# A change to a kernel

A Trainium2 kernel in raw Bass. Each change is traced through the code before it is run; then its result is given, and at the end why.

## The inputs

From the reference program:

~~~python
kernel_name = 'mk_seq_postln_d2_jaxref_r8_374d21'
~~~

The reference program's inputs, by name, type and shape:

~~~text
L0_attn_x: float32 [32, 256, 128]
L0_attn_W_qkv: float32 [384, 128]
L0_attn_b_qkv: float32 [384]
L0_attn_W_out: float32 [128, 128]
L0_attn_b_out: float32 [128]
L0_ffn_gate_w: float32 [8, 128]
L0_ffn_w1: float32 [8, 128, 128]
L0_ffn_b1: float32 [8, 128]
L0_ffn_w2: float32 [8, 128, 128]
L0_ffn_b2: float32 [8, 128]
L0_ffn_w3: float32 [8, 128, 128]
L0_ffn_b3: float32 [8, 128]
L0_ffn_sw1: float32 [128, 128]
L0_ffn_sb1: float32 [128]
L0_ffn_sw2: float32 [128, 128]
L0_ffn_sb2: float32 [128]
L0_ffn_sw3: float32 [128, 128]
L0_ffn_sb3: float32 [128]
L1_attn_w_qkv: float32 [128, 384]
L1_attn_b_qkv: float32 [384]
L1_attn_w_out: float32 [128, 128]
L1_attn_b_out: float32 [128]
L1_attn_w_gate: float32 [128, 128]
L1_attn_b_gate: float32 [128]
L1_attn_pos_bias: float32 [44, 16]
L1_ffn_gate_w: float32 [8, 128]
L1_ffn_expert_w: float32 [8, 128, 128]
~~~

## The kernel

This version passes the check below. Parts that the changes do not touch are left out, as marked.

~~~python
import concourse.bass as bass
from concourse import mybir
from contextlib import ExitStack
import numpy as np
B, T, D = 32, 256, 128
H, HD = 16, 8
E = 8
TT = T // 128
EPS = 1e-5
N_SCALES, N_TAPS = 11, 4
OFFSETS = [(1 << j) * tau for j in range(N_SCALES) for tau in range(N_TAPS)]
SHIFTS = sorted({o for o in OFFSETS if o < T})
PAIRS = [(SHIFTS[2 * p + 1], SHIFTS[2 * p]) for p in range(len(SHIFTS) // 2)]
NP = len(PAIRS)
NS = len(SHIFTS)
PAD = max(SHIFTS)
DUP = max(sum(o == s for o in OFFSETS) for s in SHIFTS)
OOB = [i for i, o in enumerate(OFFSETS) if o >= T]
ROW_D, ROW_M = 9 * HD, 96
LAG = {"X": -1, "A1": 0, "M": 0, "A2": 1, "A3": 1, "A3n": 2, "B": 2, "B2": 3, "C1": 3, "C2": 4, "C2n": 5, "D": 5, "D2": 6}
NORMS = ("A3n", "B2", "C2n", "D2")
LAST = max(LAG.values())
# ... lines 23 to 36 stand in the diff
        for s in steps.split():
            name, _, n = s.partition("*")
            self.names += [(name, i) for i in range(int(n or 1))]
        self.per_run = len(self.names)
        self.at = 0
    def done(self, name, i=0):
        assert self.names[self.at] == (name, i), (self.names[self.at], name, i)
        self.at = (self.at + 1) % self.per_run
        return self.sem
    def count(self, e, name, i=0):
        return 0 if isinstance(e, int) and e < 0 else e * self.per_run + (self.names.index((name, i)) + 1)
def dma_count(e, per_run=1):
    return 0 if isinstance(e, int) and e < 0 else (e + 1) * (16 * per_run)
def network(nc, A, out):
# ... lines 51 to 54 left out
    with ctx:
# ... lines 56 to 61 left out
        def steps(name, s):
            return Steps(sem(name), s)
# ... lines 64 to 68 left out
        wc, bc = sb("wc", [128, 4, 128]), sb("bc", [128, 4])
        woc, boc = sb("woc", [128, 128]), sb("boc", [128, TT, 128])
        ew = sb("ew", [128, E, 128])
        ident, identb, identh = sb("ident", [128, 128]), sb("identb", [128, 128], BF), sb("identh", [128, 128], H16)
# ... lines 73 to 78 left out
        xT = sb("xT", [128, T])
        x0, x2b = sb("x0", [128, TT, D]), sb("x2b", [128, TT, D])
        x0b = x0
        qk = sb("qk", [128, 2, T])
# ... lines 83 to 89 left out
        x1, x2, x3 = (sb(f"x{n}", [128, TT, D]) for n in (1, 2, 3))
# ... lines 91 to 94 left out
        def gate_buffers(n):
            return dict(L=sb(n + "L", [128, TT, E]), mx=sb(n + "mx", [128, TT]), dl=sb(n + "dl", [128, TT, E]),
                        gt=sb(n + "gt", [128, TT * E * E]), eq=sb(n + "eq", [128, TT * E * E]),
# ... lines 98 to 101 left out
        nA, nB, nC, nD = (norm_buffers("n" + n) for n in "ABCD")
# ... lines 103 to 105 left out
        x1T = sb("x1T", [128, T])
        th, bb, wa, ub = ([sb(f"{n}{i}", [128, T]) for i in range(2)] for n in ("th", "bb", "wa", "ub"))
        h9 = sb("h9", [128, E + 1, T])
        x2T, qC, kC = sb("x2T", [128, T]), sb("qC", [128, T]), sb("kC", [128, PAD + T])
        vC, tg = sb("vC", [128, PAD + T]), sb("tg", [128, T])
        prod = sb("prod", [128, NS, T])
# ... lines 112 to 117 left out
        pv = wb
        gat = sb("gat", [128, T])
        x3T = sb("x3T", [128, T])
        xs = prod
        bS, bTU = [bank("bS0"), bank("bS1")], [bank("bTU0"), bank("bTU1"), bank("bTU2")]
        bPV, b6, b7 = bank("bPV"), bank("b6"), bank("b7")
# ... lines 124 to 132 left out
        LN = "res bn*2 ag*2 nm*2"
# ... lines 134 to 137 left out
        peA3 = steps("peA3", "out")
        peB = steps("peB", "xT lg cT ab*9 z")
        peC1 = steps("peC1", "xT qk vg sc scT wT")
        peC2 = steps("peC2", "out")
        peD = steps("peD", "xT lg cT y")
        actA1 = steps("actA1", "q k")
        actM = steps("actM", "mT")
        actA2 = steps("actA2", "exp*16")
        actB = steps("actB", "xT ge cT ab*18")
        actC1 = steps("actC1", "xT q k v g exp wT")
        actD = steps("actD", "xT ge cT")
        dveA1 = steps("dveA1", "hi rest v mid lo max*16")
        dveM = steps("dveM", "neg")
        dveA3 = steps("dveA3", "rec num " + LN)
        dveBg = steps("dveBg", GATE)
# ... lines 153 to 160 stand in the diff
        poolA3 = steps("poolA3", "xbo")
        poolB = steps("poolB", "h*9")
        poolC1 = steps("poolC1", "prod*8")
        poolC2 = steps("poolC2", "xb add*2")
        poolD = steps("poolD", "xs*4")
# ... lines 166 to 172 left out
        consts = [(wqk0, "wqk0"), (wv0, "wv0"), (wo0, "wo0"), (bqk0, "bqk0"), (gw0, "gw0"), (gw1, "gw1"),
                  (w13, "w13"), (w2, "w2"), (b1, "b1"), (b3, "b3"), (b2, "b2"), (wc, "wc"), (bc, "bc"), (woc, "woc"),
                  (ew, "ew"), (ident, "ident"), (identh, "identh"), (dist, "dist"),
# ... lines 176 to 202 left out
        def _(sp):
# ... lines 204 to 215 left out
            def one(t, par, key):
                r = stages(t)
                for g in range(SLOTS):
# ... lines 219 to 223 left out
                            sp.wait_ge(dveA3.sem, dveA3.count(e - 1, "res"))
                            sp.dma_start(x0[:], x_rows[:, bass.ds(e * TT, TT), :]).then_inc(ld_x, 16)
                    if g == 2 and (e := r["A1"]) is not None:
# ... lines 227 to 231 left out
                        sp.wait_ge(peA2.sem, peA2.count(e - 2, "ST", 15))
# ... lines 233 to 239 left out
                    if g == 8:
                        for st, dg, dr, st_s, ld_s, act, used in (("B", gB, d_cB, st_cB, ld_cB, actB, (dveB, "wu", 16)),
                                                                  ("D", gD, d_cD, st_cD, ld_cD, actD, (poolD, "xs", 3))):
                            if (e := r[st]) is not None:
                                sp.wait_ge(ld_s, dma_count(e - 1))
                                sp.wait_ge(act.sem, act.count(e, "cT"))
                                for tt in range(TT):
                                    sp.dma_start(dr[tt], dg["cT"][64 * tt:64 * tt + E, :]).then_inc(st_s, 16)
                        for st, dg, dr, st_s, ld_s, act, used in (("B", gB, d_cB, st_cB, ld_cB, actB, (dveB, "wu", 16)),
                                                                  ("D", gD, d_cD, st_cD, ld_cD, actD, (poolD, "xs", 3))):
                            if (e := r[st]) is not None:
                                sp.wait_ge(st_s, dma_count(e, TT))
                                sp.wait_ge(used[0].sem, used[0].count(e - 1, used[1], used[2]))
                                sp.dma_start(dg["cb"][:].rearrange("p a b n -> p (a b n)"),
                                             bass.AP(dr.tensor, 0, [[0, 128], [1, TT * E * 128]])).then_inc(ld_s, 16)
                    if g == 14 and (e := r["C1"]) is not None:
                        sp.wait_ge(ld_w, dma_count(e - 1, N_W))
# ... lines 257 to 268 stand in the diff
                        sp.wait_ge(dveDn.sem, dveDn.count(e, "nm", 1))
                        sp.dma_start(out_rows[:, bass.ds(e * TT, TT), :], xout[:]).then_inc(st_out, 16)
            passes(sp, one)
            sp.wait_ge(st_out, dma_count(B - 1))
        @block.tensor
        def _(pe):
            mm = nc.tensor.matmul
# ... lines 276 to 279 left out
            def take(bank_no, now, t):
                if last[bank_no]:
                    st, s, name, i, when = last[bank_no]
                    pe.wait_ge(s.sem, s.count(when - LAG[st], name, i))
                last[bank_no] = (*now, t)
            def one(t, par, key):
# ... lines 286 to 293 left out
                for g in range(SLOTS):
                    if g == 0 and (e := r["A1"]) is not None:
                        take(6, ("A1", actA1, "k", 0), t)
                        pe.wait_ge(ld_xT, dma_count(e))
                        mm(b6[:, 0:T], wqk0[:, 0, :], xT[:], start=True, stop=True)
                        mm(b6[:, T:2 * T], wqk0[:, 1, :], xT[:], start=True, stop=True).then_inc(peA1.done("qk"), 1)
                    if g == 0 and (e := r["A1"]) is not None:
                        take(7, ("A1", dveA1, "v", 0), t)
                        for tt in range(TT):
# ... lines 303 to 340 stand in the diff
                                take(bn, (st, act, "cT", 0), t)
                                pe.wait_ge(dg.sem, dg.count(e, "c"))
                                nc.tensor.transpose(bk[:, 0:128], gb["c"][:].rearrange("p a b -> p (a b)"),
                                                    ident[:]).then_inc(s.done("cT"), 1)
                    if g in ST_SLOT and (e := r["A2"]) is not None:
                        for k in ST_SLOT[g]:
# ... lines 347 to 349 left out
                            take(turn_bank("ST", k), ("A2", actA2, "exp", k), t)
# ... lines 351 to 377 left out
                    if g == 1 and (e := r["D2"]) is not None:
                        take(6, ("D2", dveDn, "res", 0), t)
                        for tt in range(TT):
                            for x in range(E):
                                if tt == 0 and x % 2 == 0:
                                    pe.wait_ge(poolD.sem, poolD.count(e, "xs", x // 2))
                                i = mm(b6[:, tt * 128:tt * 128 + 128], xs[:, x, tt * 128:tt * 128 + 128], ew[:, x, :],
                                       start=(x == 0), stop=(x == E - 1))
                        i.then_inc(peD.done("y"), 1)
                    if g == 2:
                        if (e := r["B2"]) is not None:
                            take(7, ("B2", dveBn, "res", 0), t)
                            pe.wait_ge(actB.sem, actB.count(e, "cT"))
                            for tt in range(TT):
                                mm(b7[:, tt * 128:tt * 128 + 128], gB["cT"][:], b2[:, tt, :], start=True, stop=False)
                                for n in range(E + 1):
                                    if tt == 0:
                                        pe.wait_ge(poolB.sem, poolB.count(e, "h", n))
# ... lines 396 to 404 stand in the diff
                        i.then_inc(peC2.done("out"), 1)
                    if g in S_SLOT and (e := r["A1"]) is not None:
                        for k in S_SLOT[g]:
                            if k == 0:
                                pe.wait_ge(ld_stack, dma_count(e, N_STACK))
# ... lines 410 to 415 left out
                            for qt in range(TT):
                                mm(o[:, qt * T:qt * T + T], stack[par][0:ROW_M, 0, h, qt * 128:qt * 128 + 128],
# ... lines 418 to 421 left out
                    if g in AB_SLOT and (e := r["B"]) is not None:
                        for n in AB_SLOT[g]:
# ... lines 424 to 427 left out
                            mm(bAB[:, T:2 * T], w13[:, x, 1, :], x1T[:], start=True, stop=True).then_inc(peB.done("ab", n), 1)
                    if g == 10 and (e := r["C1"]) is not None:
                        take(7, ("C1", dveC1, "sc", 1), t)
                        pe.wait_ge(poolC1.sem, poolC1.count(e, "prod", 7))
                        for s in range(2):
                            for o2 in range(2):
                                for j in range(4):
                                    i = mm(b7[32 * j:32 * j + 32, s * T:s * T + T], hsum[:, o2, :],
                                           prod[:, 2 * (4 * s + j) + o2, :], start=(s == 0 and o2 == 0), stop=o2 == 1,
                                           skip_group_check=True)
                        i.then_inc(peC1.done("sc"), 1)
                    if g == 11 and (e := r["C1"]) is not None:
                        take(7, ("C1", dveC1, "sub", 0), t)
                        for tt in range(TT):
                            for s in range(2):
# ... lines 443 to 449 stand in the diff
                            for tt in range(TT):
# ... lines 451 to 457 stand in the diff
                        for s in range(2):
                            for tt in range(TT):
# ... lines 460 to 466 stand in the diff
                        for tt in range(TT):
                            i = nc.tensor.transpose(o[0:H, tt * 128:tt * 128 + 128], mneg[:, tt, :], identb[:])
                        i.then_inc(peM.done("mT"), 1)
            passes(pe, one)
        @block.scalar
        def _(act):
            act.wait_ge(ld_const, 16 * N_CONST)
            q_scale = HD ** -0.5
            nc.scalar.mul(bqk0[:, 0:1], bqk0[:, 0:1], q_scale).then_inc(setup_act, 1)
            nc.scalar.mul(b3[:], b3[:], 0.5).then_inc(setup_act, 1)
            nc.scalar.mul(bc[:, 0:1], bc[:, 0:1], q_scale).then_inc(setup_act, 1)
            nc.scalar.mul(bc[:, 3:4], bc[:, 3:4], 0.5).then_inc(setup_act, 1)
# ... lines 479 to 487 left out
            def one(t, par, key):
                r = stages(t)
                odd = 1 - par
                act_f = nc.scalar.activation
                for g in range(SLOTS):
                    if g == 0 and (e := r["A1"]) is not None:
                        act.wait_ge(peA1.sem, peA1.count(e, "qk"))
                        act.wait_ge(dveA1.sem, dveA1.count(e - 1, "lo"))
# ... lines 496 to 531 stand in the diff
                                act.wait_ge(st_cB if st == "B" else st_cD, dma_count(e - 1, TT))
                                if used:
                                    act.wait_ge(used[0].sem, used[0].count(e - 1, used[1]))
                                nc.scalar.copy(gb["cT"][:], bk[:, 0:128]).then_inc(s.done("cT"), 1)
                    if g in ST_SLOT and (e := r["A2"]) is not None:
                        for k in ST_SLOT[g]:
# ... lines 538 to 542 left out
                            act_f(P[k % 8][:].rearrange("p a b -> p (a b)"), bTU[turn_bank("ST", k)][:], ACT.Exp).then_inc(actA2.done("exp", k), 1)
                    if g in AB_SLOT and (e := r["B"]) is not None:
                        for n in AB_SLOT[g]:
                            x = expert(n)
                            act.wait_ge(peB.sem, peB.count(e, "ab", n))
                            if n >= 2:
                                act.wait_ge(dveB.sem, dveB.count(e, "wu", 2 * n - 3))
                            else:
                                act.wait_ge(dveB.sem, dveB.count(e - 1, "wu", 17))
                            bAB = bTU[turn_bank("ab", n)]
                            act_f(th[n % 2][:], bAB[:, 0:T], ACT.Tanh, bias=b1h[:, x:x + 1], scale=0.5).then_inc(actB.done("ab", 2 * n), 1)
                            act_f(bb[n % 2][:], bAB[:, T:2 * T], ACT.Identity, bias=b3[:, x:x + 1],
                                  scale=0.5).then_inc(actB.done("ab", 2 * n + 1), 1)
# ... lines 556 to 566 stand in the diff
            passes(act, one)
        @block.vector
        def _(dve):
            v = nc.vector
            for i in range(2):
                v.memset(Vz[i][:], 0.0).then_inc(setup_dve, 1)
            for z in (kC[:, 0:PAD], vC[:, 0:PAD]):
# ... lines 574 to 578 left out
            v.tensor_scalar(b1h[:], b1[:], 0.5, None, ALU.mult).then_inc(setup_dve, 1)
# ... lines 580 to 587 left out
            v.tensor_reduce(poss[:], posd[:], op=ALU.add, axis=AX.X).then_inc(setup_dve, 1)
            v.tensor_reduce(oobs[:], oobd[:], op=ALU.add, axis=AX.X).then_inc(setup_dve, 1)
            dve.wait_ge(setup_act, 9)
            v.tensor_tensor(posE[:], posE[:], posm[:], ALU.add).then_inc(setup_dve, 1)
            v.tensor_tensor(oobE[:], oobE[:], oobm[:], ALU.add).then_inc(setup_dve, 1)
            dve.wait_ge(setup_dve, SETUP_DVE)
            def moments(s, e, nb):
                dve.wait_ge(s.sem, s.count(e, "res"))
                for tt in range(TT):
                    v.bn_stats(nb["st"][:, tt, :], nb["y"][:, tt, :]).then_inc(s.done("bn", tt), 1)
                for tt in range(TT):
                    dve.wait_ge(s.sem, s.count(e, "bn", tt))
                    v.memset(nb["tick"][:, tt:tt + 1], 0.0)
                    v.bn_aggr(n_mv[:, nb["row"], tt, :], nb["st"][:, tt, :]).then_inc(s.done("ag", tt), 1)
            def inverse_roots(e, rows, parts):
                nv, ni, nr, ns = n_v[:, rows, :], n_i[:, rows, :], n_r[:, rows, :], n_s[:, rows, :]
                if 0 in parts:
                    v.tensor_scalar(nv, n_mv[:, rows, :, 1], EPS, None, ALU.add).then_inc(dveN.done("ve"), 1)
                    dve.wait_ge(dveN.sem, dveN.count(e, "ve"))
                    v.tensor_scalar(ni, nv.bitcast(I32), 1, None, ALU.logical_shift_right).then_inc(dveN.done("sh"), 1)
                    dve.wait_ge(dveN.sem, dveN.count(e, "sh"))
                    v.tensor_scalar(nr.bitcast(I32), ni, -1.0, float(0x5F3759DF), ALU.mult,
                                    ALU.add).then_inc(dveN.done("mg"), 1)
                for n in range(3):
                    if n + 1 in parts:
                        dve.wait_ge(dveN.sem, dveN.count(e, "nt", 3 * n - 1) if n else dveN.count(e, "mg"))
                        v.tensor_tensor(ns, nr, nr, ALU.mult).then_inc(dveN.done("nt", 3 * n), 1)
                        dve.wait_ge(dveN.sem, dveN.count(e, "nt", 3 * n))
                        v.scalar_tensor_tensor(ns, ns, -0.5, nv, ALU.mult, ALU.mult).then_inc(dveN.done("nt", 3 * n + 1), 1)
                        dve.wait_ge(dveN.sem, dveN.count(e, "nt", 3 * n + 1))
                        v.scalar_tensor_tensor(nr, ns, 1.5, nr, ALU.add, ALU.mult).then_inc(dveN.done("nt", 3 * n + 2), 1)
# ... lines 619 to 638 left out
                    v.tensor_tensor(o[0], lj, li, ALU.is_gt).then_inc(s.done("gt"), 1)
# ... lines 640 to 645 left out
                    v.tensor_tensor(gb["gt"][:], gb["gt"][:], gb["eq"][:], ALU.add).then_inc(s.done("add"), 1)
                for s, e, gb, bk, p in both:
                    dve.wait_ge(s.sem, s.count(e, "add"))
# ... lines 649 to 668 left out
            def one(t, par, key):
                r = stages(t)
                odd = 1 - par
                for g in range(SLOTS):
                    if g == 0 and (e := r["A1"]) is not None:
                        dve.wait_ge(actA1.sem, actA1.count(e, "k"))
                        dve.wait_ge(st_parts, dma_count(e - 1, 2))
                        v.tensor_copy(parts[:, :, 0, :], qk[:]).then_inc(dveA1.done("hi"), 1)
                    if g == 0 and (e := r["A1"]) is not None:
                        dve.wait_ge(dveA1.sem, dveA1.count(e, "hi"))
                        v.tensor_tensor(rest[:], qk[:], parts[:, :, 0, :], ALU.subtract).then_inc(dveA1.done("rest"), 1)
# ... lines 680 to 682 left out
                        v.tensor_tensor(o, b7[:, 0:T].rearrange("p (a r d) -> p a r d", r=4, d=HD),
                                        bv0[:].rearrange("p t c -> p (t c)").rearrange("p (a r d) -> p a r d", r=4, d=HD),
                                        ALU.add).then_inc(dveA1.done("v"), 1)
# ... lines 686 to 691 left out
                    if g in PV_SLOT and (e := r["C2"]) is not None:
                        for n in PV_SLOT[g]:
                            if n == 0:
                                dve.wait_ge(ld_w, dma_count(e, N_W))
                                dve.wait_ge(actC1.sem, actC1.count(e, "v"))
# ... lines 697 to 709 stand in the diff
                        v.tensor_tensor(nA["y"][:].rearrange("p t c -> p (t c)"), b6[:, 0:T],
                                        x0b[:].rearrange("p t c -> p (t c)"), ALU.add).then_inc(dveA3.done("res"), 1)
                        moments(dveA3, e, nA)
                    if g == 2 and (e := r["D2"]) is not None:
                        dve.wait_ge(peD.sem, peD.count(e, "y"))
                        dve.wait_ge(dveDn.sem, dveDn.count(e - 1, "nm", 1))
# ... lines 716 to 753 stand in the diff
                            dve.wait_ge(peC1.sem, peC1.count(e - 1, "xT"))
                            normed(dveBn, nB, x2)
                        if (e := r["A3n"]) is not None:
                            dve.wait_ge(peB.sem, peB.count(e - 1, "xT"))
                            normed(dveA3, nA, x1)
                        if (e := r["C2n"]) is not None:
                            dve.wait_ge(peD.sem, peD.count(e - 1, "xT"))
                            normed(dveC2n, nC, x3)
# ... lines 762 to 772 stand in the diff
                        gates_weigh(both)
                    if g in S_SLOT and (e := r["A1"]) is not None:
                        for k in S_SLOT[g]:
                            dve.wait_ge(peA1.sem, peA1.count(e, "S", k))
                            if k == 0:
# ... lines 778 to 780 left out
                    if g in AB_SLOT and (e := r["B"]) is not None:
                        for n in AB_SLOT[g]:
                            x = expert(n)
                            dve.wait_ge(actB.sem, actB.count(e, "ab", 2 * n + 1))
                            if n >= 2:
                                dve.wait_ge(poolB.sem, poolB.count(e, "h", n - 2))
                            else:
                                dve.wait_ge(poolB.sem, poolB.count(e - 1, "h", n + 7))
# ... lines 789 to 800 left out
                    if g == 10 and (e := r["C1"]) is not None:
                        dve.wait_ge(peC1.sem, peC1.count(e, "sc"))
                        dve.wait_ge(peC1.sem, peC1.count(e - 1, "scT"))
                        for s in range(2):
                            v.tensor_scalar(scs[:, s, :], b7[:, s * T:s * T + T], posE[:, s:s + 1], None,
                                            ALU.add).then_inc(dveC1.done("sc", s), 1)
                    if g == 11 and (e := r["C1"]) is not None:
                        dve.wait_ge(peC1.sem, peC1.count(e, "scT"))
# ... lines 809 to 815 left out
                        dve.wait_ge(actC1.sem, actC1.count(e - 1, "exp"))
# ... lines 817 to 819 left out
                    if g == 12 and (e := r["C1"]) is not None:
                        dve.wait_ge(actC1.sem, actC1.count(e, "exp"))
                        v.tensor_reduce(sC[:], es[:].rearrange("p t a h -> p t h a"), op=ALU.add,
                                        axis=AX.X).then_inc(dveC1.done("sum"), 1)
                        dve.wait_ge(dveC1.sem, dveC1.count(e, "sum"))
                        v.reciprocal(rC[:], sC[:]).then_inc(dveC1.done("rec"), 1)
                        dve.wait_ge(dveC1.sem, dveC1.count(e, "rec"))
# ... lines 827 to 833 stand in the diff
            passes(dve, one)
        @block.gpsimd
        def _(pool):
            tt_ = nc.gpsimd.tensor_tensor
            pool.wait_ge(ld_const, 16 * N_CONST)
            pool.wait_ge(setup_dve, SETUP_DVE)
            def one(t, par, key):
                r = stages(t)
                odd = 1 - par
                for g in range(SLOTS):
                    if g == 3:
                        if (e := r["A3"]) is not None:
                            pool.wait_ge(ld_x, dma_count(e))
                            pool.wait_ge(dveA3.sem, dveA3.count(e - 1, "res"))
                            tt_(x0b[:], x0[:], bo0[:], ALU.add).then_inc(poolA3.done("xbo"), 1)
                    if g == 5 and (e := r["C2"]) is not None:
                        for n, (a, b, w) in enumerate(((0, 8, 4), (4, 12, 4))):
                            pool.wait_ge(dveC2.sem, dveC2.count(e, "pv", 4 * n + 3))
                            tt_(pv[:, a:a + w, :], pv[:, a:a + w, :], pv[:, b:b + w, :],
                                ALU.add).then_inc(poolC2.done("add", n), 1)
                    if 7 <= g < 11 and (e := r["C1"]) is not None:
                        if g == 7:
                            pool.wait_ge(actC1.sem, actC1.count(e, "k"))
                            pool.wait_ge(peC1.sem, peC1.count(e - 1, "sc"))
                            pool.wait_ge(peD.sem, peD.count(e + LAG["C1"] - LAG["D2"], "y"))
                        for p in (2 * (g - 7), 2 * (g - 7) + 1):
                            tt_(prod[:, 2 * p:2 * p + 2, :], shifted(kC, p), qC[:].unsqueeze(1).to_broadcast([128, 2, T]),
                                ALU.mult).then_inc(poolC1.done("prod", p), 1)
                    if g == 11 and (e := r["C1"]) is not None:
# ... lines 863 to 874 stand in the diff
                            pool.wait_ge(ld_cD, dma_count(e))
                            pool.wait_ge(actD.sem, actD.count(e, "xT"))
                            pool.wait_ge(peD.sem, peD.count(e - 1, "y"))
                            if (c1 := r["C1"]) is not None:
                                pool.wait_ge(peC1.sem, peC1.count(c1, "sc"))
                        tt_(xs[:, 2 * i:2 * i + 2, :].rearrange("p x (t n) -> p x t n", t=TT),
# ... lines 881 to 886 stand in the diff
    i = np.arange(128)
    d = -slopes[:, None, None].astype(np.float64) * np.abs(i[:, None] - i[None, :])
    hi = d.astype(np.float16)
    lo = (d - hi.astype(np.float64)).astype(np.float16)
    dist = np.stack([hi, lo], 1).transpose(2, 0, 1, 3)
# ... lines 892 to 905 left out
    rows = np.zeros((ROW_M + 1 - ROW_D, 2, H, T), np.uint16)
    far = slopes[:, None].astype(np.float64) * np.abs(t - 128)
    for n, part in enumerate(three(-far)):
        rows[n, 0] = np.where(first, one, 0)
        rows[n, 1] = np.where(second, part, 0)
# ... lines 911 to 920 left out
def kernel(**inputs):
# ... lines 922 to 934 left out
    dist, rows, identb = distance_tables()
# ... lines 936 to 943 left out
    for tt in range(TT):
# ... lines 945 to 991 left out
~~~

## The check

Each version is built for the chip and then run in the instruction-level simulator with its race detector on. The run must end, and the outputs must be finite and agree with the reference within bounds. A version can fail by a data race, a semaphore race, a deadlock, NaN or inf, wrong values, a read of memory that it has not written, or a refusal by the build. The simulator fills memory that was never written with NaN and refuses most reads of bytes that still belong to an earlier tile.

## Change 1, to the kernel above

~~~diff
--- before.py
+++ after.py
@@ -23,14 +23,14 @@
 LOOP_FROM = LAST + 1
 LOOP_TO = LOOP_FROM + (B - 1 - LOOP_FROM) // 2 * 2
 SLOTS = 20
-XS_SLOT = {12: 0, 14: 1, 15: 2, 17: 3}
-AB_SLOT = {11: (0,), 13: (1,), 14: (2,), 15: (3,), 16: (4, 5), 17: (6,), 18: (7,), 19: (8,)}
-ST_SLOT = {1: (0, 1), 2: (2,), 3: (3,), 4: (4, 5), 5: (6, 7), 6: (8,), 7: (9,), 8: (10, 11), 9: (12, 13), 10: (14, 15)}
-PVM_SLOT = {5: 0, 7: 1, 9: 2, 11: 3}
-S_SLOT = {5: (0, 1), 6: (2,), 7: (3,), 8: (4,), 9: (5, 6), 10: (7, 8), 11: (9, 10), 12: (11,), 13: (12,), 14: (13,),
-          15: (14,), 16: (15,)}
+XS_SLOT = {11: 0, 13: 1, 14: 2, 15: 3}
+AB_SLOT = {g: (g - 11,) for g in range(11, 20)}
+ST_SLOT = {1: (0, 1), 2: (2,), 3: (3,), 4: (4, 5), 5: (6, 7), 7: (8, 9), 8: (10, 11), 9: (12, 13), 10: (14, 15)}
+PVM_SLOT = {6: 0, 7: 1, 9: 2, 11: 3}
+S_SLOT = {5: (0, 1), 6: (2,), 7: (3, 4), 8: (5, 6), 9: (7, 8), 10: (9, 10), 11: (11, 12), 12: (13,), 13: (14,),
+          14: (15,)}
 PV_ORDER = (0, 1, 4, 5, 2, 3, 6, 7)
-PV_SLOT = {1: (0, 1), 2: (2, 3), 3: (4, 5), 4: (6, 7)}
+PV_SLOT = {1: (0, 1, 2, 3), 2: (4, 5), 3: (6, 7)}
 class Steps:
     def __init__(self, sem, steps):
         self.sem, self.names = sem, []
@@ -153,8 +153,8 @@
         dveB = steps("dveB", "wu*18")
         dveBn = steps("dveBn", LN)
         dveC1 = steps("dveC1", "sc*2 mx m2 sub subo sum rec w")
-        dveC2 = steps("dveC2", "pv*8")
-        dveC2n = steps("dveC2n", "add*3 gt " + LN)
+        dveC2 = steps("dveC2", "pv*8 add*3 gt")
+        dveC2n = steps("dveC2n", LN)
         dveN = steps("dveN", "ve sh mg nt*9")
         dveDg = steps("dveDg", GATE)
         dveDn = steps("dveDn", LN)
@@ -257,12 +257,12 @@
                         sp.wait_ge(actC1.sem, actC1.count(e, "wT"))
                         sp.dma_start(d_w.rearrange("s p n -> p s n"), wT[:]).then_inc(st_w, 16)
                         sp.wait_ge(st_w, dma_count(e))
-                        sp.wait_ge(dveC2n.sem, dveC2n.count(e - 1, "gt"))
+                        sp.wait_ge(dveC2.sem, dveC2.count(e - 1, "gt"))
                         for d in range(HD):
                             sp.dma_start(wb[H * d:H * d + H].rearrange("p (s j) n -> p s j n", s=2),
                                          bass.AP(d_w.tensor, 0, [[T, H], [128 * T, 2], [H * T, NP], [1, T]])
                                          ).then_inc(ld_w, 16)
-                    if g == 18 and (e := r["M"]) is not None:
+                    if g == 16 and (e := r["M"]) is not None:
                         sp.wait_ge(actM.sem, actM.count(e, "mT"))
                         sp.dma_start(stack[par][ROW_M:ROW_M + 1, 0], mT[:]).then_inc(ld_m, 16)
                     if g == 6 and (e := r["D2"]) is not None:
@@ -303,38 +303,36 @@
                             i = mm(b7[:, tt * 128:tt * 128 + 128], xT[:, tt * 128:tt * 128 + 128], wv0[:],
                                    start=True, stop=True)
                         i.then_inc(peA1.done("v"), 1)
-                    if g == 6:
-                        for st, bk, bn, s, act, src, prev in (("C1", b7, 7, peC1, actC1, x2, dveBn),
-                                                              ("B", b6, 6, peB, actB, x1, dveA3),
-                                                              ("D", b6, 6, peD, actD, x3, dveC2n)):
-                            if (e := r[st]) is not None:
-                                take(bn, (st, act, "xT", 0), t)
-                                pe.wait_ge(prev.sem, prev.count(e, "nm", 1))
-                                for tt in range(TT):
-                                    i = nc.tensor.transpose(bk[:, tt * 128:tt * 128 + 128], src[:, tt, :], ident[:])
-                                i.then_inc(s.done("xT"), 1)
-                            if st == "B" and (e := r["C1"]) is not None:
-                                take(7, ("C1", actC1, "k", 0), t)
-                                pe.wait_ge(actC1.sem, actC1.count(e, "xT"))
-                                mm(b7[:, 0:T], wc[:, 0, :], x2T[:], start=True, stop=True)
-                                mm(b7[:, T:2 * T], wc[:, 1, :], x2T[:], start=True,
-                                   stop=True).then_inc(peC1.done("qk"), 1)
-                    if g == 7:
+                    if g in (7, 8):
                         for st, bk, bn, s, act, xt, gw, dg in (("B", b6, 6, peB, actB, x1T, gw0, dveBg),
                                                                ("D", b6, 6, peD, actD, x3T, gw1, dveDg)):
-                            if (e := r[st]) is not None:
+                            if g == (7 if st == "B" else 8) and (e := r[st]) is not None:
                                 take(bn, (st, dg, "cp", 0), t)
                                 pe.wait_ge(act.sem, act.count(e, "xT"))
                                 for tt in range(TT):
                                     i = mm(bk[:, tt * E:tt * E + E], xt[:, tt * 128:tt * 128 + 128], gw[:],
                                            start=True, stop=True)
                                 i.then_inc(s.done("lg"), 1)
-                            if st == "B" and (e := r["C1"]) is not None:
-                                take(7, ("C1", actC1, "g", 0), t)
-                                mm(b7[:, 0:T], wc[:, 2, :], x2T[:], start=True, stop=True)
-                                mm(b7[:, T:2 * T], wc[:, 3, :], x2T[:], start=True,
-                                   stop=True).then_inc(peC1.done("vg"), 1)
-                    if g == 9:
+                    if g == 7 and (e := r["C1"]) is not None:
+                        take(7, ("C1", actC1, "k", 0), t)
+                        pe.wait_ge(actC1.sem, actC1.count(e, "xT"))
+                        mm(b7[:, 0:T], wc[:, 0, :], x2T[:], start=True, stop=True)
+                        mm(b7[:, T:2 * T], wc[:, 1, :], x2T[:], start=True, stop=True).then_inc(peC1.done("qk"), 1)
+                    if g == 8 and (e := r["C1"]) is not None:
+                        take(7, ("C1", actC1, "g", 0), t)
+                        mm(b7[:, 0:T], wc[:, 2, :], x2T[:], start=True, stop=True)
+                        mm(b7[:, T:2 * T], wc[:, 3, :], x2T[:], start=True, stop=True).then_inc(peC1.done("vg"), 1)
+                    if g in (6, 7):
+                        for st, bk, bn, s, act, src, prev in (("B", b6, 6, peB, actB, x1, dveA3),
+                                                              ("C1", b7, 7, peC1, actC1, x2, dveBn),
+                                                              ("D", b6, 6, peD, actD, x3, dveC2n)):
+                            if g == (7 if st == "D" else 6) and (e := r[st]) is not None:
+                                take(bn, (st, act, "xT", 0), t)
+                                pe.wait_ge(prev.sem, prev.count(e, "nm", 1))
+                                for tt in range(TT):
+                                    i = nc.tensor.transpose(bk[:, tt * 128:tt * 128 + 128], src[:, tt, :], ident[:])
+                                i.then_inc(s.done("xT"), 1)
+                    if g == 10:
                         for st, bk, bn, s, act, dg, gb in (("B", b6, 6, peB, actB, dveBg, gB),
                                                            ("D", b7, 7, peD, actD, dveDg, gD)):
                             if (e := r[st]) is not None:
@@ -396,9 +394,9 @@
                                     i = mm(b7[:, tt * 128:tt * 128 + 128], h9[:, n, tt * 128:tt * 128 + 128],
                                            w2[:, expert(n), :], start=False, stop=(n == E))
                             i.then_inc(peB.done("z"), 1)
-                    if g == 8 and (e := r["C2"]) is not None:
+                    if g == 5 and (e := r["C2"]) is not None:
                         take(7, ("C2", dveC2n, "res", 0), t)
-                        pe.wait_ge(dveC2n.sem, dveC2n.count(e, "gt"))
+                        pe.wait_ge(dveC2.sem, dveC2.count(e, "gt"))
                         for tt in range(TT):
                             i = mm(b7[:, tt * 128:tt * 128 + 128], gat[:, tt * 128:tt * 128 + 128], woc[:],
                                    start=True, stop=True)
@@ -443,7 +441,7 @@
                                 i = nc.tensor.transpose(b7[:, tt * T + s * 128:tt * T + s * 128 + 128],
                                                         scs[:, s, tt * 128:tt * 128 + 128], ident[:])
                         i.then_inc(peC1.done("scT"), 1)
-                    if g == 14:
+                    if g == 12:
                         if (e := r["A3"]) is not None:
                             take(6, ("A3", dveA3, "res", 0), t)
                             pe.wait_ge(dveA3.sem, dveA3.count(e, "num"))
@@ -451,7 +449,7 @@
                                 i = mm(b6[:, tt * 128:tt * 128 + 128], attnT[:, tt * 128:tt * 128 + 128], wo0[:],
                                        start=True, stop=True)
                             i.then_inc(peA3.done("out"), 1)
-                    if g == 14 and (e := r["C1"]) is not None:
+                    if g == 13 and (e := r["C1"]) is not None:
                         take(7, ("C1", actC1, "wT", 0), t)
                         pe.wait_ge(dveC1.sem, dveC1.count(e, "w"))
                         wv = wn[:].rearrange("p t a h -> p t (a h)")
@@ -460,7 +458,7 @@
                                 i = nc.tensor.transpose(b7[:, s * T + tt * 128:s * T + tt * 128 + 128],
                                                         wv[:, tt, s * 128:s * 128 + 128], ident[:])
                         i.then_inc(peC1.done("wT"), 1)
-                    if g == 18 and (e := r["M"]) is not None:
+                    if g == 16 and (e := r["M"]) is not None:
                         take(7, ("M", actM, "mT", 0), t)
                         pe.wait_ge(dveM.sem, dveM.count(e, "neg"))
                         o = b7[:].bitcast(BF)
@@ -496,36 +494,35 @@
                         act_f(qk[:, 0, :], b6[:, 0:T], ACT.Identity, bias=bqk0[:, 0:1],
                               scale=q_scale).then_inc(actA1.done("q"), 1)
                         act_f(qk[:, 1, :], b6[:, T:2 * T], ACT.Identity, bias=bqk0[:, 1:2]).then_inc(actA1.done("k"), 1)
-                    if g == 6:
-                        if (e := r["C1"]) is not None:
-                            act.wait_ge(peC1.sem, peC1.count(e, "xT"))
-                            nc.scalar.copy(x2T[:], b7[:, 0:T]).then_inc(actC1.done("xT"), 1)
-                        if (e := r["B"]) is not None:
-                            act.wait_ge(peB.sem, peB.count(e, "xT"))
-                            act.wait_ge(peB.sem, peB.count(e - 1, "ab", 8))
-                            nc.scalar.copy(x1T[:], b6[:, 0:T]).then_inc(actB.done("xT"), 1)
-                        if (e := r["C1"]) is not None:
-                            act.wait_ge(peC1.sem, peC1.count(e, "qk"))
-                            act.wait_ge(poolC1.sem, poolC1.count(e - 1, "prod", 7))
-                            act_f(qC[:], b7[:, 0:T], ACT.Identity, bias=bc[:, 0:1], scale=q_scale).then_inc(actC1.done("q"), 1)
-                            act_f(kC[:, PAD:], b7[:, T:2 * T], ACT.Identity, bias=bc[:, 1:2]).then_inc(actC1.done("k"), 1)
-                        if (e := r["D"]) is not None:
-                            act.wait_ge(peD.sem, peD.count(e, "xT"))
-                            act.wait_ge(poolD.sem, poolD.count(e - 1, "xs", 3))
-                            nc.scalar.copy(x3T[:], b6[:, 0:T]).then_inc(actD.done("xT"), 1)
+                    if g == 6 and (e := r["B"]) is not None:
+                        act.wait_ge(peB.sem, peB.count(e, "xT"))
+                        act.wait_ge(peB.sem, peB.count(e - 1, "ab", 8))
+                        nc.scalar.copy(x1T[:], b6[:, 0:T]).then_inc(actB.done("xT"), 1)
+                    if g == 6 and (e := r["C1"]) is not None:
+                        act.wait_ge(peC1.sem, peC1.count(e, "xT"))
+                        nc.scalar.copy(x2T[:], b7[:, 0:T]).then_inc(actC1.done("xT"), 1)
                     if g == 7 and (e := r["C1"]) is not None:
+                        act.wait_ge(peC1.sem, peC1.count(e, "qk"))
+                        act.wait_ge(poolC1.sem, poolC1.count(e - 1, "prod", 7))
+                        act_f(qC[:], b7[:, 0:T], ACT.Identity, bias=bc[:, 0:1], scale=q_scale).then_inc(actC1.done("q"), 1)
+                        act_f(kC[:, PAD:], b7[:, T:2 * T], ACT.Identity, bias=bc[:, 1:2]).then_inc(actC1.done("k"), 1)
+                    if g == 7 and (e := r["D"]) is not None:
+                        act.wait_ge(peD.sem, peD.count(e, "xT"))
+                        act.wait_ge(poolD.sem, poolD.count(e - 1, "xs", 3))
+                        nc.scalar.copy(x3T[:], b6[:, 0:T]).then_inc(actD.done("xT"), 1)
+                    if g == 8 and (e := r["C1"]) is not None:
                         act.wait_ge(peC1.sem, peC1.count(e, "vg"))
                         act.wait_ge(dveC2.sem, dveC2.count(e - 1, "pv", 7))
-                        act.wait_ge(dveC2n.sem, dveC2n.count(e - 1, "gt"))
+                        act.wait_ge(dveC2.sem, dveC2.count(e - 1, "gt"))
                         act_f(vC[:, PAD:], b7[:, 0:T], ACT.Identity, bias=bc[:, 2:3]).then_inc(actC1.done("v"), 1)
                         act_f(tg[:], b7[:, T:2 * T], ACT.Tanh, bias=bc[:, 3:4], scale=0.5).then_inc(actC1.done("g"), 1)
-                    if g == 8:
+                    if g == 9:
                         for st, s, dg, gb in (("B", actB, dveBg, gB), ("D", actD, dveDg, gD)):
                             if (e := r[st]) is not None:
                                 act.wait_ge(dg.sem, dg.count(e, "sub"))
                                 act.wait_ge(dg.sem, dg.count(e - 1, "sum"))
                                 act_f(gb["ge"][:], gb["dl"][:], ACT.Exp).then_inc(s.done("ge"), 1)
-                    if g == 9:
+                    if g == 10:
                         for st, s, p, gb, bk, used in (("B", actB, peB, gB, b6, (peB, "z")), ("D", actD, peD, gD, b7, None)):
                             if (e := r[st]) is not None:
                                 act.wait_ge(p.sem, p.count(e, "cT"))
@@ -556,11 +553,11 @@
                     if g == 11 and (e := r["C1"]) is not None:
                         act.wait_ge(dveC1.sem, dveC1.count(e, "subo"))
                         act_f(es[:], ds[:], ACT.Exp).then_inc(actC1.done("exp"), 1)
-                    if g == 14 and (e := r["C1"]) is not None:
+                    if g == 13 and (e := r["C1"]) is not None:
                         act.wait_ge(peC1.sem, peC1.count(e, "wT"))
                         act.wait_ge(st_w, dma_count(e - 1))
                         nc.scalar.copy(wT[:].rearrange("p a b -> p (a b)"), b7[:]).then_inc(actC1.done("wT"), 1)
-                    if g == 18 and (e := r["M"]) is not None:
+                    if g == 16 and (e := r["M"]) is not None:
                         act.wait_ge(peM.sem, peM.count(e, "mT"))
                         act.wait_ge(ld_m, dma_count(e - 1))
                         nc.scalar.copy(mT[:], b7[:].bitcast(BF)[0:H, 0:T]).then_inc(actM.done("mT"), 1)
@@ -697,13 +694,13 @@
                             p = PV_ORDER[n]
                             v.tensor_tensor(pv[:, 2 * p:2 * p + 2, :], wb[:, 2 * p:2 * p + 2, :], shifted(vC, p),
                                             ALU.mult).then_inc(dveC2.done("pv", n), 1)
-                    if g == 13 and (e := r["A3"]) is not None:
+                    if g == 11 and (e := r["A3"]) is not None:
                         dve.wait_ge(pePV.sem, pePV.count(e, "PV", 3))
                         v.reciprocal(rden[:], bPV[:, T:2 * T]).then_inc(dveA3.done("rec"), 1)
                         dve.wait_ge(dveA3.sem, dveA3.count(e, "rec"))
                         dve.wait_ge(peA3.sem, peA3.count(e - 1, "out"))
                         v.tensor_tensor(attnT[:], bPV[:, 0:T], rden[:], ALU.mult).then_inc(dveA3.done("num"), 1)
-                    if g == 14 and (e := r["A3"]) is not None:
+                    if g == 13 and (e := r["A3"]) is not None:
                         dve.wait_ge(peA3.sem, peA3.count(e, "out"))
                         dve.wait_ge(poolA3.sem, poolA3.count(e, "xbo"))
                         dve.wait_ge(dveA3.sem, dveA3.count(e - 1, "nm", 1))
@@ -716,38 +713,42 @@
                         v.tensor_tensor(nD["y"][:].rearrange("p t c -> p (t c)"), b6[:, 0:T],
                                         x3[:].rearrange("p t c -> p (t c)"), ALU.add).then_inc(dveDn.done("res"), 1)
                         moments(dveDn, e, nD)
-                    if g == 7 and (e := r["C2"]) is not None:
-                        dve.wait_ge(poolC2.sem, poolC2.count(e, "add", 1))
-                        v.tensor_tensor(pv[:, 0:4, :], pv[:, 0:4, :], pv[:, 4:8, :], ALU.add).then_inc(dveC2n.done("add", 0), 1)
-                        dve.wait_ge(dveC2n.sem, dveC2n.count(e, "add", 0))
-                        v.tensor_tensor(pv[:, 0:2, :], pv[:, 0:2, :], pv[:, 2:4, :], ALU.add).then_inc(dveC2n.done("add", 1), 1)
-                        dve.wait_ge(dveC2n.sem, dveC2n.count(e, "add", 1))
-                        v.tensor_tensor(pv[:, 0, :], pv[:, 0, :], pv[:, 1, :], ALU.add).then_inc(dveC2n.done("add", 2), 1)
-                        dve.wait_ge(dveC2n.sem, dveC2n.count(e, "add", 2))
-                        dve.wait_ge(actC1.sem, actC1.count(e, "g"))
-                        dve.wait_ge(peC2.sem, peC2.count(e - 1, "out"))
-                        v.scalar_tensor_tensor(gat[:], tg[:], 1.0, pv[:, 0, :], ALU.add,
-                                               ALU.mult).then_inc(dveC2n.done("gt"), 1)
                     if g == 3 and (e := r["B2"]) is not None:
                         dve.wait_ge(peB.sem, peB.count(e, "z"))
                         dve.wait_ge(dveBn.sem, dveBn.count(e - 1, "nm", 1))
                         v.tensor_tensor(nB["y"][:].rearrange("p t c -> p (t c)"), b7[:, 0:T],
                                         x1[:].rearrange("p t c -> p (t c)"), ALU.add).then_inc(dveBn.done("res"), 1)
                         moments(dveBn, e, nB)
-                    if g == 9 and (e := r["C2"]) is not None:
-                        dve.wait_ge(peC2.sem, peC2.count(e, "out"))
-                        dve.wait_ge(poolC2.sem, poolC2.count(e, "xb"))
-                        dve.wait_ge(dveC2n.sem, dveC2n.count(e - 1, "nm", 1))
-                        v.tensor_tensor(nC["y"][:].rearrange("p t c -> p (t c)"), b7[:, 0:T],
-                                        x2b[:].rearrange("p t c -> p (t c)"), ALU.add).then_inc(dveC2n.done("res"), 1)
-                        moments(dveC2n, e, nC)
-                    if g == 4 and (present := [n for n, st in enumerate(NORMS) if r[st] is not None]):
+                    present = [n for n, st in enumerate(NORMS) if r[st] is not None]
+                    if g == 4 and present:
                         rows = slice(present[0], present[-1] + 1)
                         eN = t - LAG["A3n"]
                         for n, s in enumerate((dveA3, dveBn, dveC2n, dveDn)):
                             if n in present:
                                 dve.wait_ge(s.sem, s.count(r[NORMS[n]], "ag", 1))
-                        inverse_roots(eN, rows, range(4))
+                        inverse_roots(eN, rows, (0,))
+                    if g == 4 and (e := r["C2"]) is not None:
+                        dve.wait_ge(poolC2.sem, poolC2.count(e, "add", 1))
+                        v.tensor_tensor(pv[:, 0:4, :], pv[:, 0:4, :], pv[:, 4:8, :], ALU.add).then_inc(dveC2.done("add", 0), 1)
+                    if g == 4 and present:
+                        inverse_roots(eN, rows, (1,))
+                    if g == 4 and (e := r["C2"]) is not None:
+                        dve.wait_ge(dveC2.sem, dveC2.count(e, "add", 0))
+                        v.tensor_tensor(pv[:, 0:2, :], pv[:, 0:2, :], pv[:, 2:4, :], ALU.add).then_inc(dveC2.done("add", 1), 1)
+                    if g == 4 and present:
+                        inverse_roots(eN, rows, (2,))
+                    if g == 4 and (e := r["C2"]) is not None:
+                        dve.wait_ge(dveC2.sem, dveC2.count(e, "add", 1))
+                        v.tensor_tensor(pv[:, 0, :], pv[:, 0, :], pv[:, 1, :], ALU.add).then_inc(dveC2.done("add", 2), 1)
+                    if g == 4 and present:
+                        inverse_roots(eN, rows, (3,))
+                    if g == 4 and (e := r["C2"]) is not None:
+                        dve.wait_ge(dveC2.sem, dveC2.count(e, "add", 2))
+                        dve.wait_ge(actC1.sem, actC1.count(e, "g"))
+                        dve.wait_ge(peC2.sem, peC2.count(e - 1, "out"))
+                        v.scalar_tensor_tensor(gat[:], tg[:], 1.0, pv[:, 0, :], ALU.add,
+                                               ALU.mult).then_inc(dveC2.done("gt"), 1)
+                    if g == 4 and present:
                         dve.wait_ge(dveN.sem, dveN.count(eN, "nt", 8))
                         if (e := r["B2"]) is not None:
                             dve.wait_ge(poolC2.sem, poolC2.count(e - 1, "xb"))
@@ -762,11 +763,18 @@
                         if (e := r["D2"]) is not None:
                             dve.wait_ge(st_out, dma_count(e - 1))
                             normed(dveDn, nD, xout)
-                    if g == 7:
+                    if g == 6 and (e := r["C2"]) is not None:
+                        dve.wait_ge(peC2.sem, peC2.count(e, "out"))
+                        dve.wait_ge(poolC2.sem, poolC2.count(e, "xb"))
+                        dve.wait_ge(dveC2n.sem, dveC2n.count(e - 1, "nm", 1))
+                        v.tensor_tensor(nC["y"][:].rearrange("p t c -> p (t c)"), b7[:, 0:T],
+                                        x2b[:].rearrange("p t c -> p (t c)"), ALU.add).then_inc(dveC2n.done("res"), 1)
+                        moments(dveC2n, e, nC)
+                    if g == 8:
                         both = [(s, r[st], gb, bk, p) for st, s, gb, bk, p in
                                 (("B", dveBg, gB, b6, peB), ("D", dveDg, gD, b6, peD)) if r[st] is not None]
                         gates_rank(both)
-                    if g == 8:
+                    if g == 9:
                         both = [(s, r[st], gb, a, p, over) for st, s, gb, a, p, over in
                                 (("B", dveBg, gB, actB, peB, "ge"), ("D", dveDg, gD, actD, peD, "sel"))
                                 if r[st] is not None]
@@ -827,7 +835,7 @@
                         dve.wait_ge(peC1.sem, peC1.count(e - 1, "wT"))
                         v.tensor_tensor(wn[:], es[:, :, 0:NS, :], rC[:].unsqueeze(2).to_broadcast([128, TT, NS, H]),
                                         ALU.mult).then_inc(dveC1.done("w"), 1)
-                    if g == 17 and (e := r["M"]) is not None:
+                    if g == 15 and (e := r["M"]) is not None:
                         dve.wait_ge(dveA1.sem, dveA1.count(e, "max", 15))
                         dve.wait_ge(peM.sem, peM.count(e - 1, "mT"))
                         v.tensor_scalar(mneg[:], mx[:], -1.0, None, ALU.mult).then_inc(dveM.done("neg"), 1)
@@ -863,12 +871,6 @@
                         pool.wait_ge(dveC2n.sem, dveC2n.count(e - 1, "res"))
                         pool.wait_ge(dveBn.sem, dveBn.count(e, "nm", 1))
                         tt_(x2b[:], x2[:], boc[:], ALU.add).then_inc(poolC2.done("xb"), 1)
-                    if g in AB_SLOT and (e := r["B"]) is not None:
-                        for n in AB_SLOT[g]:
-                            pool.wait_ge(dveB.sem, dveB.count(e, "wu", 2 * n + 1))
-                            if n == 0:
-                                pool.wait_ge(peB.sem, peB.count(e - 1, "z"))
-                            tt_(h9[:, n, :], wa[n % 2][:], ub[n % 2][:], ALU.mult).then_inc(poolB.done("h", n), 1)
                     if g in XS_SLOT and (e := r["D"]) is not None:
                         i = XS_SLOT[g]
                         if i == 0:
@@ -881,6 +883,12 @@
                             gD["cb"][:, :, 2 * i:2 * i + 2, :].rearrange("p t x n -> p x t n"),
                             x3T[:].rearrange("p (t n) -> p t n", t=TT).unsqueeze(1).to_broadcast([128, 2, TT, 128]),
                             ALU.mult).then_inc(poolD.done("xs", i), 1)
+                    if g in AB_SLOT and (e := r["B"]) is not None:
+                        for n in AB_SLOT[g]:
+                            pool.wait_ge(dveB.sem, dveB.count(e, "wu", 2 * n + 1))
+                            if n == 0:
+                                pool.wait_ge(peB.sem, peB.count(e - 1, "z"))
+                            tt_(h9[:, n, :], wa[n % 2][:], ub[n % 2][:], ALU.mult).then_inc(poolB.done("h", n), 1)
             passes(pool, one)
 def distance_tables():
     slopes = np.power(np.float32(2.0), np.float32(8.0) * np.arange(0, -H, -1, dtype=np.float32) / np.float32(H))
~~~

### Trace

1. The diff, hunk by hunk.
 - Slot tables: XS 11/13/14/15; AB one expert per slot 11..19; ST; PVM 6/7/9/11; S has `7: (3, 4)` and ends at 14; PV 1..3.
 - `dveC2` becomes "pv*8 add*3 gt", `dveC2n` becomes LN only.
 - SP: the `wb` reload waits on `dveC2` "gt"; the mT store moves from g 18 to 16.
 - PE: xT for B and C1 at g 6, for D at g 7; lg for B at g 7, for D at g 8; C1 qk at g 7, vg at g 8; cT at g 10; C2 out at g 5; A3 out at g 12; wT at g 13; mT at g 16. Banks 6 and 7.
 - ACT: the matching copies move to g 6 to 10, 13 and 16.
 - DVE: A3 num at g 11, A3 res at g 13; the C2 tree (`pv`, `gat`) is interleaved with `inverse_roots` at g 4; C2 res at g 6; gates_rank at g 8; gates_weigh at g 9; mneg at g 15.
 - Pool: the XS block now precedes the AB block.

2. Slot tables as sets. ST lists 0..15 once each: 0,1 / 2 / 3 / 4,5 / 6,7 / 8,9 / 10,11 / 12,13 / 14,15. S: 0,1 / 2 / 3,4 / 5,6 / 7,8 / 9,10 / 11,12 / 13 / 14 / 15, also 16. AB: 0..8. PV: 0..3, 4,5, 6,7. No index is lost or repeated, so the `done` name order stays valid for these.

3. `dveC2` counting. Per run there are 8 + 3 + 1 = 12 names. DVE emits pv 0..7 at g 1..3, then add 0, add 1, add 2, gt at g 4, which matches the list. `dveC2n` emits res, bn, ag at g 6 for e = t-4; nm comes at g 4 of the next t, where C2n is t-5. The order res bn bn ag ag nm nm holds. The waits on "gt" (SP g 14, PE g 5, ACT g 8) all name `dveC2` now. Closed.

4. C2 tree at g 4. Is the Pool half done first? `dve.wait_ge(poolC2.sem, poolC2.count(e, "add", 1))` sits in DVE g 4, while Pool produces it at g 5. Pool before that runs g 3 `xbo`, waiting on ld_x and on dveA3 "res" of e-1, an earlier pass. Pool "add" waits on pv 3 and pv 7, DVE g 1 to 3. The Pool "xb" of B2 needs dveBn nm of this t, which DVE writes at g 4 after the tree. Its slot header is left out. `poolC2` is listed as "xb add*2", and the xb for element e comes in B2's pass, t = e+3, before the adds at e+4. In Pool's text the xb block stands after the g 11 header, so it is not shown to precede the adds. Nothing printed makes a cycle here.

5. `inverse_roots` in parts. Part 0 issues ve, sh, mg; parts 1 to 3 issue nt 0..8, each with its own wait: n = 0 waits mg, n = 1 waits nt 2, n = 2 waits nt 5. The interleaved adds increment a different semaphore. In-place adds wait for the previous add through `dveC2`. Closed.

6. PE order in g 6 to 8, bank 6. Program order in g 6: B xT, C1 xT. In g 7: B lg, C1 qk, D xT. In g 8: D lg, C1 vg. The `done` order is peB xT, lg; peC1 xT, qk, vg; peD xT, lg. All agree with the lists, so no assertion fires.

7. What does D xT wait for? `take` waits on the consumer recorded by the last user of the bank. B lg at g 7 ran `take(bn, (st, dg, "cp", 0), t)` with bn = 6, leaving last[6] = ("B", dveBg, "cp", 0, t). C1 qk takes bank 7 only. D xT then calls `take(bn, (st, act, "xT", 0), t)` on bank 6 and issues `pe.wait_ge(dveBg.sem, dveBg.count(t-2, "cp"))`. So PE, in slot 7, stands until DVE has copied this pass's B logits.

8. Where does DVE do "cp"? The head of `gates_rank` is left out, but it alone is handed `bk` = b6 and the peB semaphore, and its comparison "gt" needs the logits. It is now called under `if g == 8:`. Before the change it ran at g 7, ahead of that slot's S block, and D's transpose came at g 6, ahead of B lg; PE's wait for cp then stood at D lg in g 7.

9. Can DVE reach g 8 while PE stands in step 7? DVE slot 7 has `if g in S_SLOT and (e := r["A1"]) is not None`, with S_SLOT[7] = (3, 4): `dve.wait_ge(peA1.sem, peA1.count(e, "S", k))` for k = 3. PE produces S 3 in its own `if g in S_SLOT` block of g 7. In PE's text that block follows the `if g in (6, 7)` block, the cT block, the ST block and the B2 and C2 blocks. S 2 was issued at g 6, so the semaphore stops at S 2's value. S 3 lies behind the D xT wait on the same instruction stream.

10. The cycle by numbers. D has lag 5, B lag 2, A1 lag 0. At t = 5: A1 e = 5, B e = 3, D e = 0, all inside B = 32.
 - PE, slot 7, D xT for e = 0, waits for dveBg cp of e = 3.
 - DVE, slot 7, waits for peA1 S 3 of e = 5, before its slot 8 call of `gates_rank`.
 - PE would issue S 3 only after D xT.
 Could another engine give either increment? No: `peA1.done` is PE's and `dveBg.done` is DVE's. For t = 3 and 4, D is absent, so the take on bank 6 does not occur and those passes go on. A middle pass, t = 16, has the same three stages and would hang too. At the tail, t ≥ 32, A1 is absent and the link is missing, but t = 5 comes first.

11. Is a slot boundary anything but program order? `for g in range(SLOTS)` only emits instructions; waits hold the stream. The Trainium skill's architecture page states that each engine has its own instruction stream and synchronizes through semaphores, so nothing lets PE pass its own wait to reach S 3.

12. Remaining places.
 - PE cT at g 10, for D on bank 7: take waits for actC1 g (ACT g 8), earlier. ACT ge at g 9 needs dg "sub", DVE g 8. Fine.
 - DVE A3 num at g 11 needs PV 3, PVM_SLOT 11, in the same slot as PE's; its PE lines are left out, but they stand before the S block.
 - mneg at g 15 follows max 15 at g 14. mT at g 16 follows it.
 - Pool xs 0 at g 11 waits for ld_cD and poolC1 prod's reader "sc" (PE g 10). It protects `xs = prod`. Pool's swap with the h block starts no new cycle: PE ab and ACT do not wait for xs.
 - C2 out at g 5, bank 7: read by DVE g 6, then C1 xT at g 6 takes 7 with the dveC2n "res" wait. DVE g 6 reaches it before its S 2 wait. Fine.

13. Weighing. The passes before t = 5 show no unordered access among the printed lines; the moved users of banks 6 and 7 are still guarded by `take`. The PE/DVE cycle of steps 7 to 10 does not depend on timing. The only unseen point is the place of "cp" inside `gates_rank`. The forecast is a deadlock in pass t = 5, with PE at D's transpose and DVE at S 3.

Verdict before the run: it deadlocks (chance of passing: 5 in 100).

### Result

The version deadlocked.

~~~text
DeadlockException: Deadlock detected!
simulate(): machine quiescent with 7 timeline(s) still parked — deadlock:
  Core 0: PE waits for DVE, DVE waits for PE.
  The program has branches, so an instruction said to be still to come may never run.
  Core 0: PE is stuck at I-2334 (EventSemaphore, just before kernel.py:333): dveBg (Sem118) is 36 and must be >= 37. DVE I-7689 (TensorCopy, kernel.py:624) would add 1, but comes 3 instructions after I-7684, where DVE is stuck; 83 more instructions would add to it.
  Core 0: DVE is stuck at I-7684 (TensorReduce, kernel.py:787): peA1 (Sem100) is 95 and must be >= 96. PE I-2368 (Matmult, kernel.py:418) would add 1, but comes 30 instructions after I-2334, where PE is stuck; 84 more instructions would add to it.
  Core 0: ACT is stuck at I-5715 (EventSemaphore, just before kernel.py:512): peD (Sem108) is 0 and must be >= 1. PE I-2336 (Matmult, kernel.py:333) would add 1, but comes 2 instructions after I-2334, where PE is stuck; 39 more instructions would add to it.
  Core 0: SP is stuck at I-274 (DMACopy, kernel.py:247): actB (Sem112) is 64 and must be >= 66. ACT I-5736 (Activation, kernel.py:524) would add 1, but comes 14 instructions after I-5715, where ACT is stuck; 145 more instructions would add to it.
  Core 0: PL is stuck at I-10342 (EventSemaphore, just before kernel.py:882): ld_cD (Sem141) is 0 and must be >= 16. SP I-285 (DMACopy, kernel.py:253) would add 16, but comes 8 instructions after I-274, where SP is stuck; 9 more instructions would add to it.
~~~

## Trying a fix

Steps 7 to 10 found it: PE at D's transpose needs `dveBg` 37 (36 present), B's "cp"; DVE needs `peA1` 96 (95 present), which is S 3 of e = 5. D's transpose must precede B's logits on bank 6, but follow C1's qk, which ACT awaits first.

~~~diff
--- before.py
+++ after.py
@@ -304,14 +304,4 @@
                                    start=True, stop=True)
                         i.then_inc(peA1.done("v"), 1)
-                    if g in (7, 8):
-                        for st, bk, bn, s, act, xt, gw, dg in (("B", b6, 6, peB, actB, x1T, gw0, dveBg),
-                                                               ("D", b6, 6, peD, actD, x3T, gw1, dveDg)):
-                            if g == (7 if st == "B" else 8) and (e := r[st]) is not None:
-                                take(bn, (st, dg, "cp", 0), t)
-                                pe.wait_ge(act.sem, act.count(e, "xT"))
-                                for tt in range(TT):
-                                    i = mm(bk[:, tt * E:tt * E + E], xt[:, tt * 128:tt * 128 + 128], gw[:],
-                                           start=True, stop=True)
-                                i.then_inc(s.done("lg"), 1)
                     if g == 7 and (e := r["C1"]) is not None:
                         take(7, ("C1", actC1, "k", 0), t)
@@ -333,4 +323,14 @@
                                     i = nc.tensor.transpose(bk[:, tt * 128:tt * 128 + 128], src[:, tt, :], ident[:])
                                 i.then_inc(s.done("xT"), 1)
+                    if g in (7, 8):
+                        for st, bk, bn, s, act, xt, gw, dg in (("B", b6, 6, peB, actB, x1T, gw0, dveBg),
+                                                               ("D", b6, 6, peD, actD, x3T, gw1, dveDg)):
+                            if g == (7 if st == "B" else 8) and (e := r[st]) is not None:
+                                take(bn, (st, dg, "cp", 0), t)
+                                pe.wait_ge(act.sem, act.count(e, "xT"))
+                                for tt in range(TT):
+                                    i = mm(bk[:, tt * E:tt * E + E], xt[:, tt * 128:tt * 128 + 128], gw[:],
+                                           start=True, stop=True)
+                                i.then_inc(s.done("lg"), 1)
                     if g == 10:
                         for st, bk, bn, s, act, dg, gb in (("B", b6, 6, peB, actB, dveBg, gB),
~~~

In slot 7 PE now issues C1 qk, D xT, then B lg. D xT waits for `actB` "xT" of slot 6, and B lg for `actD` "xT", whose inputs PE has already issued. Only D lg waits for B's "cp", after S 3 and S 4. The `done` order of each counter is unchanged. The remaining risk is a fault in the D and D2 work that the deadlock kept from running; the printed waits show none. Chance of passing: 85 in 100.

The patched version passed the check.

The patched version passed; it was not run on a chip. The patch cures the cycle. B's logits now wait for ACT's copy of D's transpose, and `vg` precedes D's logits, an order not needed. "must precede" is too strict: D's transpose issued after S 3 and S 4 would break this cycle too. "but follow C1's qk" is too strict as well: with D's transpose ahead of B's logits, it is the logits that must follow qk, since ACT awaits qk before it copies the transpose; the transpose itself need not. "Only D lg waits" holds where D is present; before t = 5 B's cT takes bank 6 with that wait.

## Why change 1 failed

The rule comes from the code: each engine runs its own stream in program order, and `take` makes PE wait for the consumer of the bank's last user. In the first kernel D's transpose at g 6 preceded B's `lg`, and `gates_rank` at g 7 preceded that slot's S block.

A chip would hang too (not run): the Trainium skill's page on hangs names unsatisfiable waits, and its PSUM page says matmuls start in program order.

The trace in hindsight. The forecast of the trace was right; steps 7 to 10 decided it.

Step 4 is false in "Its slot header is left out": `if g == 11 and (e := r["C1"]) is not None:` is printed directly above the xb waits, so xb is issued at t = e + 3, a pass before the adds.

Step 12 is false in "PE ab and ACT do not wait for xs": ACT has `act.wait_ge(poolD.sem, poolD.count(e - 1, "xs", 3))` before it writes x3T.

Step 8's place of cp rested on left-out lines; I-7689 settles it. Step 12's PV 3 order rested on left-out PE lines, so step 13 is false in calling the place of "cp" the only unseen point. The patched version keeps the Pool swap and the other moved slots, so those doubts close for the check.

To carry over. When steps move between slots on several engines that share a PSUM bank, recompute which consumer each bank-taking wait now names, and check that this consumer's engine can reach it without needing anything issued later on the waiting engine.
